# A change to a kernel

A Trainium2 kernel in raw Bass. Each change is traced through the code before it is run; then its result is given, and at the end why.

## The inputs

From the reference program:

~~~python
kernel_name = 'mk_xattn_ffn_d1_seqx_r4_7d5f06'
~~~

The reference program's inputs, by name, type and shape:

~~~text
x: float32 [32, 256, 256]
ctx_1024: float32 [32, 256, 256]
mask_BxS2_bf0: bool [32, 256]
L0_xattn_Wq: float32 [256, 1024]
L0_xattn_Wk: float32 [256, 1024]
L0_xattn_Wv: float32 [256, 1024]
L0_xattn_Wo: float32 [1024, 256]
L0_xattn_bo: float32 [256]
L0_ffn_router_w: float32 [32, 256]
L0_ffn_router_b: float32 [32]
L0_ffn_weights1: float32 [32, 256, 64]
L0_ffn_bias1: float32 [32, 64]
L0_ffn_weights2: float32 [32, 64, 256]
L0_ffn_bias2: float32 [32, 256]
~~~

## The kernel

This version passes the check below. Parts that the changes do not touch are left out, as marked.

~~~python
import numpy as np
import concourse.bass as bass
import concourse.mybir as mybir
F32 = mybir.dt.float32
F32R = mybir.dt.float32r
BF16 = mybir.dt.bfloat16
I32 = mybir.dt.int32
U32 = mybir.dt.uint32
U8 = mybir.dt.uint8
ALU = mybir.AluOpType
ACT = mybir.ActivationFunctionType
AX = mybir.AxisListType
B, N, D, H, DH = 32, 256, 256, 16, 64
INNER = H * DH
E, FH_ = 32, 64
PAIRS = H // 2
STEPS = B * PAIRS
TOK = B * N
PAGE = 128
PAGES = (TOK - (E - 1) + PAGE - 1) // PAGE + (E - 1)
ROW = 260
C_MEAN, C_RSTD, C_ID, C_EXP = 256, 257, 258, 259
GRP = 5
NRT, NFW, NFX, NFO = 24, 3, 4, 8
NFH = 3
NGRP = PAGES // GRP
PRE0 = -(-(E + 1) // GRP)
ROUND = 1.5 * 2.0 ** 23 * PAGE
WARM = 15
PG = 15
FLT_MAX = float(np.finfo(np.float32).max)
EPS = 1e-5
ITEMS = [("v", 1, 0), ("xT", 0, 1), ("v", 2, 0), ("v", 3, 0), None, ("v", 0, 1), ("x2T", 0, -1), None]
AHEAD = 3
SPLIT_ROWS = B - 2
K_LG = 15
SLOTS = 4
NXR = 3
FIRST, LAST = -13, STEPS + 20
def later(b):
    return 5 if b < SPLIT_ROWS - 1 else 2 if b < SPLIT_ROWS else 0
def items_of(i):
    row, k = i // PAIRS, i % PAIRS
    out = []
    if 0 <= i + AHEAD < STEPS:
        out.append(("qk", (i + AHEAD) // PAIRS, (i + AHEAD) % PAIRS))
    if i == -1:
        out.append(("v", 0, 0))
    elif ITEMS[k] and i != -3:
        kind, idx, ahead = ITEMS[k]
        out.append((kind, row + ahead, idx))
    out += [("lg", b, 0) for b in range(B) if i == PAIRS * b + K_LG + later(b)]
    return [it for it in out if 0 <= it[1] < B]
def attention_ffn_kernel(nc, x, ctx, mask, wq, wk, wv, wo, bo, rwt, rb, w1, w2, b1, out):
# ... lines 55 to 60 left out
    with ExitStack() as c:
        def sb(name, shape, dt=F32):
            return c.enter_context(nc.sbuf_tensor(name, shape, dt))
        def sem(name):
            return c.enter_context(nc.semaphore(name))
        pages = nc.dram_tensor("pages", [PAGES * PAGE, ROW], F32, kind="Internal").ap()
        pages_g = pages.rearrange("(g p) c -> p g c", p=128)
        with nc.sbuf_tensor("wqkv", [128, 6, 2, INNER], F32R) as WW:
            W = {n: [WW[:, 2 * k + part, :, :] for part in range(2)] for k, n in enumerate("qkv")}
        EW = sb("ew", [128, E, 2 * FH_ + D])
        WO = (sb("woh", [128, PAIRS, D], F32R), sb("wol", [128, PAIRS, D], F32R))
        RWT = sb("rwt", [128, 2, E])
        RB = sb("rb", [128, 2, E])
        BO = sb("bo", [128, 2, D])
# ... lines 75 to 82 left out
        X = sb("x", [128, 2, 2, D])
        CT = sb("ct", [128, 2, 2, N])
        XBO = sb("xbo", [128, 2, 2, D])
        XH = sb("xh", [128, 2, D])
        XT = (sb("xth", [128, 2, 2, N], F32R), sb("xtl", [128, 2, 2, N], F32R))
        CTT = (sb("ctth", [128, 2, 2, N], F32R), sb("cttl", [128, 2, 2, N], F32R))
        QK = sb("qk", [128, SLOTS, 4, N], F32R)
        HD = sb("hd", [128, SLOTS, 2, 128 + 2 * N], F32R)
        KD = sb("kd", [128, SLOTS, 2, N], F32R)
        V = sb("v", [128, 2, 2, INNER])
        PBT = sb("pbt", [128, 2, 2, 2, 386])
        PB, PT = PBT[:, 0, :, :, :], PBT[:, 1, :, :, :]
        OT = (sb("oth", [128, 2, N], F32R), sb("otl", [128, 2, N], F32R))
        MK = sb("mk", [128, 2, N], U8)
        MF = sb("mf", [128, N])
        MN = sb("mn", [128, N])
        M = sb("m", [128, 2, 384])
        DG = sb("dg", [128, 2, 128])
        dgr = sb("dgr", [128, 1])
        dg4 = sb("dg4", [128, 2, 2, 2])
        st1, mv1, ve1, rs1 = sb("st1", [128, 2, 6]), sb("mv1", [128, 2, 2]), sb("ve1", [128, 2]), sb("rs1", [128, 2])
        st2, ve2 = sb("st2", [128, 2, 6]), sb("ve2", [128, 2])
        nm, sm, rc = (sb(n, [128, 2, 4]) for n in ("nm", "sm", "rc"))
        sd = sb("sd", [128, 2, 4])
        XR = sb("xr", [128, NXR, 2, ROW])
        XX = sb("xx", [128, 2, 2, D])
        XH2, X2T = XX[:, 0, :, :], XX[:, 1, :, :]
        LG = sb("lg", [128, 2, E])
        LS = sb("ls", [128, 2, E])
        X2P = sb("x2p", [128, 3, 2, N], BF16)
        RWP = sb("rwp", [128, 2, 3, E], BF16)
# ... lines 114 to 117 left out
        OH = sb("oh", [128, 2, E], BF16)
        RK = sb("rk", [128, 2, E])
# ... lines 120 to 131 left out
        xr_flat = XR[:, :, :, :].rearrange("p a t c -> p (a t c)")
        xx_flat = XX[:, :, :, :].rearrange("p a t d -> p (a t d)")
        def parts(a, n, count, at=0):
            return [a[:, at + j * n:at + (j + 1) * n] for j in range(count)]
        RT = parts(v_flat, ROW, 15) + parts(pbt_flat, ROW, NRT - 15)
        FX = parts(xx_flat, D, 4)
        FXT, FHT = parts(x_flat, D, 2), parts(x_flat, 128, NFH, 2 * D)
        FW = parts(ct_flat, 3 * FH_, NFW)
        B1 = xbo_flat[:, 0:E]
        FO = [MF[:, :], MN[:, :], DG[:, :, :].rearrange("p j n -> p (j n)")] + parts(M[:, :, :].rearrange("p j n -> p (j n)"), D, 3) + parts(XH[:, :, :].rearrange("p t d -> p (t d)"), D, 2)
        PIECES = [("q", 0, 128), ("k", 0, 128), ("q", 128, 512), ("k", 128, 512), ("v", 0, 512), ("q", 512, 1024), ("k", 512, 1024),
                  ("v", 512, 1024), ("o", 0, 4), ("o", 4, 8)]
        STG = [v_flat[:, 0:256], v_flat[:, 256:512], v_flat[:, 512:1280], v_flat[:, 1280:2048], pbt_flat[:, 0:1024], xr_flat[:, 0:1024],
               xx_flat[:, :], pbt_flat[:, 1544:2568], v_flat[:, 2048:3072], v_flat[:, 3072:4096]]
        def piece(k, part):
            n, c0, c1 = PIECES[k]
            if n == "o":
                return STG[k].rearrange("p (c n) -> p c n", n=D), WO[part][:, c0:c1, :]
            return STG[k].rearrange("p (c n) -> p c n", c=2), W[n][part][:, :, c0:c1]
        PS = c.enter_context(nc.psum_tensor("ps", [128, 8, 512], F32))
        B_S, B_PT, B_O, B_WO, B_IT = 0, 2, 4, 5, 6
        B_H, B_Y = 2, 4
        SCORES = ((B_S + 1, 0, 1, 1), (B_S, 0, 0, 0), (B_S, 128, 1, 0), (B_S, N, 0, 1))
        RKP = PS[:, B_O, 320:320 + 3 * E]
        l_w = [sem(f"l_w{k}") for k in range(len(PIECES))]
        l_qk = [sem(f"l_qk{j}") for j in range(SLOTS)]
        l_c = [sem(f"l_c{j}") for j in range(5)]
        l_x, l_ct, l_mk = ([sem(f"{n}{j}") for j in range(2)] for n in ("l_x", "l_ct", "l_mk"))
        l_pre = [sem(f"l_pre{k}") for k in range(NGRP - PRE0 + 1)]
        w_lo = [sem(f"w_lo{k}") for k in range(len(PIECES))]
        p_s, p_it, p_pt, p_pv, p_wo, p_rk = (sem(n) for n in ("p_s", "p_it", "p_pt", "p_pv", "p_wo", "p_rk"))
        a_w, a_ex, a_pt, a_oh, a_xt, a_ct, a_qk, a_v, a_x2t = (
            sem(n) for n in ("a_w", "a_ex", "a_pt", "a_oh", "a_xt", "a_ct", "a_qk", "a_v", "a_x2t"))
        (v_c, v_mx, v_rc, v_pn, v_ol, v_xt, v_st, v_xh, v_dg, v_x2, v_s2, v_xh2, v_lg, v_oh, v_cn, v_pg, v_ad, v_t, v_ql, v_fx, v_m8, v_mi, v_ex, v_ls) = (
            sem(n) for n in ("v_c", "v_mx", "v_rc", "v_pn", "v_ol", "v_xt", "v_st", "v_xh", "v_dg", "v_x2", "v_s2", "v_xh2",
                             "v_lg", "v_oh", "v_cn", "v_pg", "v_ad", "v_t", "v_ql", "v_fx", "v_m8", "v_mi", "v_ex", "v_ls"))
        g_c, g_rs, g_xb, g_m, g_r2, g_id, g_t, g_kd, g_ct, g_rw, g_p = (
            sem(n) for n in ("g_c", "g_rs", "g_xb", "g_m", "g_r2", "g_id", "g_t", "g_kd", "g_ct", "g_rw", "g_p"))
        g_sc = [[sem(f"g_sc{j}{t}") for t in range(2)] for j in range(NXR)]
        f_rt = [sem(f"f_rt{j}") for j in range(NRT)]
        f_w = [sem(f"f_w{j}") for j in range(3)]
        f_o = [sem(f"f_o{j}") for j in range(NFO)]
        fv_x, fp_t, fa_t, fa_w, fp_h, fa_h, fp_y, fv_o, fv_1 = (
            sem(n) for n in ("fv_x", "fp_t", "fa_t", "fa_w", "fp_h", "fa_h", "fp_y", "fv_o", "fv_1"))
        def flat(a):
            return a.rearrange("p c n -> p (c n)")
        def bank_of(it):
            return B_IT + seq[it] % 2
        def step_of(b, k):
            return PAIRS * b + k + (later(b) if k >= K_LG else 0)
        def row_at(i, k):
            for b in range(B):
                if step_of(b, k) == i:
                    return b
        def first_row_of(g):
            return max(0, -(-(GRP * g - E) // 2))
        def fill_step(g):
            return 2 * g + 4 if g < PRE0 else PAIRS * first_row_of(g) + 8
        SPLITS = {-8: (0, 1), -7: (2,), -6: (3,), -2: (4,), -1: (5, 6), 0: (7,), 2: (8,), 4: (9,)}
        DVE_SPLITS = 5
        K_ST1, K_RS1, K_XH = -11, -9, -8
        K_LOAD, K_CT, K_M, K_DG, K_XB = -16, -8, -6, -1, -3
        K_X2, K_RS2, K_XH2, K_RK, K_PG, K_ADDR = 11, 11, 13, 18, 19, 22
        K_SPLIT = (14, 15, 16, 17, 17)
        block = c.enter_context(nc.Block())
        @block.sync
        def _(sp):
            def load_x(b):
                if b >= 2:
                    sp.wait_ge(v_xh, 2 * (b - 1))
                    sp.wait_ge(g_xb, b - 1)
                sp.dma_start(X[:, b % 2, :, :], x_v[b]).then_inc(l_x[b % 2], 16)
            def load_context(b):
                if b >= 2:
                    sp.wait_ge(g_ct, b - 1)
                sp.dma_start(CT[:, b % 2, :, :], c_v[b]).then_inc(l_ct[b % 2], 16)
            def load_mask(b):
                if b >= 2:
                    sp.wait_ge(g_m, 4 * (b - 1))
                sp.dma_start(MK[:, b % 2, :], mask[b].partition_broadcast(128)).then_inc(l_mk[b % 2], 16)
# ... lines 212 to 225 left out
            def weights(k):
                n, c0, c1 = PIECES[k]
                src = {"q": wq, "k": wk, "v": wv, "o": wo}[n].rearrange("(c p) n -> p c n", p=128)
                sp.dma_start(piece(k, 0)[0], src[:, c0:c1, :] if n == "o" else src[:, :, c0:c1]).then_inc(l_w[k], 16)
# ... lines 230 to 284 left out
        def _(pe):
# ... lines 286 to 305 left out
            def transpose_x(it):
                b, bank = it[1], PS[:, bank_of(it), :]
                bank_free(it)
                pe.wait_ge(v_xh, 2 * (b + 1))
                for ch in range(2):
                    for t in range(2):
                        ins = pe.transpose(bank[:, ch * 256 + t * 128:ch * 256 + t * 128 + 128],
                                           XH[:, t, ch * 128:ch * 128 + 128], ident[:, :])
                ins.then_inc(p_it, 1)
# ... lines 315 to 337 left out
            def values_of_context(it):
                _, b, idx = it
                j, t, half, bank = b % 2, idx % 2, idx // 2, PS[:, bank_of(it), :]
                bank_free(it)
                if b == 0 and idx in (0, 2):
                    pe.wait_ge(w_lo[4 if idx == 0 else 7], 1)
                for ch in range(2):
                    (ch_hi, ch_lo), cols = [a[:, j, ch, t * 128:t * 128 + 128] for a in CTT], slice(half * 512, half * 512 + 512)
                    pe.matmul(bank, ch_hi, W["v"][0][:, ch, cols], start=ch == 0, stop=False)
                    pe.matmul(bank, ch_hi, W["v"][1][:, ch, cols], start=False, stop=False)
                    ins = pe.matmul(bank, ch_lo, W["v"][0][:, ch, cols], start=False, stop=ch == 1)
                ins.then_inc(p_it, 1)
            def transpose_x2(it):
                b, bank = it[1], PS[:, bank_of(it), :]
                bank_free(it)
                pe.wait_ge(v_xh2, 2 * (b + 1))
                for ch in range(2):
                    for t in range(2):
                        ins = pe.transpose(bank[:, ch * 256 + t * 128:ch * 256 + t * 128 + 128],
                                           XH2[:, t, ch * 128:ch * 128 + 128], ident[:, :])
                ins.then_inc(p_it, 1)
# ... lines 359 to 381 left out
            def item(it):
                if it[0] == "qk":
                    queries_keys(it)
                elif it[0] == "v":
                    values_of_context(it)
                elif it[0] == "xT":
                    transpose_x(it)
                elif it[0] == "x2T":
                    transpose_x2(it)
                else:
                    route(it)
            def scores(i):
                j = i % SLOTS
                def second(h, dst):
                    pe.matmul(dst, HD[:, j, h, 0:128], HD[:, j, h, 128:128 + N], start=True, stop=False)
                    return pe.matmul(dst, HD[:, j, h, 0:128], HD[:, j, h, 128 + N:], start=False, stop=True)
                pe.wait_ge(l_qk[j], 128 * (i // SLOTS + 1))
                if i >= 1:
                    pe.wait_ge(v_mx, 4 * i)
                second(1, PS[:, B_S + 1, 0:N]).then_inc(p_s, 1)
                for n, (q, k) in enumerate(((0, 0), (0, 1), (3, 0))):
                    pe.matmul(PS[:, B_S, 0:N], QK[:, j, q, 0:128], KD[:, j, k, :], start=n == 0, stop=n == 2)
                second(0, PS[:, B_S, N:2 * N]).then_inc(p_s, 1)
            def transposes(i):
                pe.wait_ge(v_pn, 2 * i + 2)
                for h in range(2):
                    if i >= 1:
                        pe.wait_ge(a_pt, 2 * (i - 1) + h + 1)
                    for k in range(3):
                        ins = pe.transpose(PS[:, B_PT + h, k * 128 + k // 2:k * 128 + k // 2 + 128],
                                           PB[:, i % 2, h, k * 128:k * 128 + 128], ident[:, :])
                    ins.then_inc(p_pt, 1)
            def ranks_of(b):
                done = min(step_of(b, K_RK) - 2, STEPS)
                pe.wait_ge(v_oh, 2 * (b + 1))
                pe.wait_ge(a_oh, done)
                pe.wait_ge(v_ol, done)
                pe.matmul(RKP[:, 0:E], tri[:, :], OH[:, 0, :], start=True, stop=True)
                pe.matmul(RKP[:, E:2 * E], tri[:, :], OH[:, 1, :], start=True, stop=False)
                pe.matmul(RKP[:, E:2 * E], ones[:, :], OH[:, 0, :], start=False, stop=True)
                pe.matmul(RKP[:, 2 * E:3 * E], ones[:, :], OH[:, 0, :], start=True, stop=False)
                pe.matmul(RKP[:, 2 * E:3 * E], ones[:, :], OH[:, 1, :], start=False, stop=True).then_inc(p_rk, 1)
            def values(i):
                b, p = divmod(i, PAIRS)
                j = b % 2
                if i >= 1:
                    pe.wait_ge(a_oh, i)
                    pe.wait_ge(v_ol, i)
                ranked = row_at(i + 1, K_RK)
                if ranked is not None:
                    pe.wait_ge(v_cn, 2 * (ranked + 1))
                pe.wait_ge(a_pt, 2 * i + 2)
                if i == 0:
                    pe.wait_ge(v_c, 6)
                if p in (0, 4):
                    pe.wait_ge(a_v, 4 * b + (2 if p == 0 else 4))
                for k in range(2):
                    for h in range(2):
                        col = (2 * p + h) * 64
                        ins = pe.matmul(PS[64 * h:64 * h + 64, B_O, 128 * k:N + 1], V[:, j, k, col:col + 64],
                                        PT[:, i % 2, h, 257 * k:257 + 129 * k], start=k == 0, stop=k == 1)
                ins.then_inc(p_pv, 1)
            def project(i):
                b, p = divmod(i, PAIRS)
                if b == 0 and p in (0, 4):
                    pe.wait_ge(w_lo[8 + p // 4], 1)
                if i == STEPS - 1:
                    pe.wait_ge(a_oh, i + 1)
                    pe.wait_ge(v_ol, i + 1)
                if p == 0 and b >= 1:
                    pe.wait_ge(v_x2, b)
                for t in range(2):
                    (oh, ol), (wh, wl) = [a[:, i % 2, t * 128:t * 128 + 128] for a in OT], [w[:, p, :] for w in WO]
                    dst = PS[:, B_WO, t * D:t * D + D]
                    pe.matmul(dst, oh, wh, start=p == 0 and t == 0, stop=False, skip_group_check=True)
                    pe.matmul(dst, oh, wl, start=False, stop=False, skip_group_check=True)
                    ins = pe.matmul(dst, ol, wh, start=False, stop=p == PAIRS - 1, skip_group_check=True)
                ins.then_inc(p_wo, 1)
            def keep_warm(n):
                for _ in range(n):
                    pe.matmul(PS[:, B_S, :], XT[0][:, 0, 0, 0:128], XT[0][:, 0, :, :], start=True, stop=True)
            for i in range(FIRST, LAST):
                its = items_of(i)
                if i == STEPS + 3:
                    pe.wait_ge(v_mx, 4 * STEPS)
                    keep_warm(15)
                if i in (0, 1):
# ... lines 469 to 487 left out
            def f_expert(j):
                pe.wait_ge(f_rt[j % NRT], 16 * (j // NRT + 1))
                experts[j] = pe.value_load(RT[j % NRT][0:1, C_EXP:C_EXP + 1].bitcast(I32), min_val=0, max_val=E - 1)
            def f_transposes(j):
                pe.wait_ge(fv_x, j + 1)
                for ch in range(2):
                    ins = pe.transpose(PS[:, j % 2, ch * 128:ch * 128 + 128], FX[j % NFX][:, ch * 128:ch * 128 + 128], ident[:, :])
                ins.then_inc(fp_t, 1)
            def f_hidden(j):
                pe.wait_ge(fa_t, j + 1)
                pe.wait_ge(fa_w, j + 1)
                for ch in range(2):
                    ins = pe.matmul(PS[:, B_H + j % 2, 0:128], FW[j % NFW][:, ch * FH_:ch * FH_ + 2 * FH_],
                                    FXT[j % 2][:, ch * 128:ch * 128 + 128], start=ch == 0, stop=ch == 1)
                ins.then_inc(fp_h, 1)
            def f_out(j):
                if j == 0:
                    pe.wait_ge(f_w[1], 16)
                pe.wait_ge(fa_h, j + 1)
                if j >= 2:
                    pe.wait_ge(fv_o, j - 1)
                pe.matmul(PS[:, B_Y + j % 2, 0:D], FHT[j % NFH][0:FH_ + 1, :],
                          EW[0:FH_ + 1, bass.ds(experts[j], 1), 2 * FH_:].rearrange("p e n -> p (e n)"), start=True, stop=True).then_inc(fp_y, 1)
# ... lines 511 to 522 left out
        def _(act):
            def split(k):
                act.wait_ge(l_w[k], 16)
                src, hi = piece(k, 0)
                act.copy(hi, src).then_inc(a_w, 1)
            def evacuate(it):
                kind, b, idx = it
                j, bank = b % 2, PS[:, bank_of(it), :]
                if kind == "xT":
                    act.wait_ge(p_it, seq[it] + 1)
                    act.copy(flat(XT[0][:, j, :, :]), bank).then_inc(a_xt, 1)
                elif kind == "qk":
                    i = PAIRS * b + idx
                    act.wait_ge(p_it, seq[it] + 1)
                    if i >= SLOTS:
                        act.wait_ge(p_s, 2 * (i - SLOTS + 1))
                    act.copy(QK[:, i % SLOTS, 0:2, :].rearrange("p s n -> p (s n)"), bank).then_inc(a_qk, 1)
                elif kind == "v":
                    t, half = idx % 2, idx // 2
# ... lines 542 to 545 left out
                    elif b == 1 and idx == 0:
                        act.wait_ge(w_lo[8], 1)
                        act.wait_ge(w_lo[9], 1)
                    act.copy(V[:, j, t, half * 512:half * 512 + 512], bank).then_inc(a_v, 1)
                elif kind == "x2T":
                    act.wait_ge(p_it, seq[it] + 1)
                    if 1 <= b <= SPLIT_ROWS:
                        act.wait_ge(g_p, 5 * b)
                    act.copy(flat(X2T[:, :, :]), bank).then_inc(a_x2t, 1)
            def context_high(b):
                act.wait_ge(l_ct[b % 2], 16 * (b // 2 + 1))
                if b >= 2:
                    act.wait_ge(p_it, max(seq[("qk", b - 2, PAIRS - 1)], seq[("v", b - 2, 3)]) + 1)
                act.copy(flat(CTT[0][:, b % 2, :, :]), flat(CT[:, b % 2, :, :])).then_inc(a_ct, 1)
            def out_high(k):
                act.wait_ge(v_fx, k + 1)
                if k >= 2:
                    act.wait_ge(p_wo, k - 1)
                act.copy(OT[0][:, k % 2, :], PS[:, B_O, 0:N]).then_inc(a_oh, 1)
            def exponentials(i):
                if i >= 2:
                    act.wait_ge(v_rc, 2 * (i - 1))
                for n, (_bank, _at, h, qb) in enumerate(SCORES):
                    q, buf = 2 * h + qb, PB[:, i % 2, h, qb * 128:128 + 256 * qb]
                    act.wait_ge(v_mx, 4 * i + n + 1)
                    act.activation(buf, buf, ACT.Exp, bias=nm[:, i % 2, q:q + 1], scale=-1.0,
                                   accum_out=sm[:, i % 2, q:q + 1]).then_inc(a_ex, 1)
            def transposed(k):
                if k == 0:
                    act.wait_ge(w_lo[7], 1)
                for h in range(2):
                    act.wait_ge(p_pt, 2 * k + h + 1)
                    if h == 0 and k >= 2:
                        act.wait_ge(p_pv, k - 1)
                    act.copy(PT[:, k % 2, h, 0:385], PS[:, B_PT + h, 0:385]).then_inc(a_pt, 1)
            for i in range(FIRST, LAST):
                its = items_of(i)
# ... lines 583 to 600 left out
            def f_expert(j):
                act.wait_ge(f_rt[j % NRT], 16 * (j // NRT + 1))
                experts[j] = act.value_load(RT[j % NRT][0:1, C_EXP:C_EXP + 1].bitcast(I32), min_val=0, max_val=E - 1)
            def f_w1(j):
                if j == 0:
                    act.wait_ge(f_w[0], 16)
                if j >= NFW:
                    act.wait_ge(fp_h, j - NFW + 1)
                act.copy(FW[j % NFW][:, 0:2 * FH_], EW[:, bass.ds(experts[j], 1), 0:2 * FH_].rearrange("p e n -> p (e n)")).then_inc(fa_w, 1)
            def f_relu(j):
                if j == 0:
                    act.wait_ge(f_w[2], 16)
                act.wait_ge(fp_h, j + 1)
                if j >= NFH:
                    act.wait_ge(fp_y, j - NFH + 1)
                act.activation(FHT[j % NFH][0:FH_, :], PS[0:FH_, B_H + j % 2, 0:128], ACT.Relu, scale=1.0,
                               bias=B1[0:FH_, bass.ds(experts[j], 1)]).then_inc(fa_h, 1)
            def f_xt(j):
                act.wait_ge(fp_t, j + 1)
                if j >= 2:
                    act.wait_ge(fp_h, j - 1)
                act.copy(FXT[j % 2], PS[:, j % 2, 0:D]).then_inc(fa_t, 1)
# ... lines 623 to 636 left out
        def _(dve):
            dve.memset(ones[:, :], 1.0).then_inc(v_c, 1)
            dve.memset(cnt[:, :, :], 0.0).then_inc(v_c, 1)
            dve.memset(incl[:, :, :], 0.0).then_inc(v_c, 1)
            dve.memset(PS[:, B_PT:B_PT + 2, 256:257], 0.0).then_inc(v_c, 1)
            dve.memset(dg4[:, :, :, 1:2], 0.0).then_inc(v_c, 1)
            def split_low(k):
                dve.wait_ge(a_w, k + 1)
                src, hi = piece(k, 0)
                dve.tensor_tensor(piece(k, 1)[1], src, hi.bitcast(F32), ALU.subtract).then_inc(w_lo[k], 1)
            def qk_low(it):
                i = PAIRS * it[1] + it[2]
                dve.wait_ge(a_qk, i + 1)
                dve.tensor_tensor(QK[:, i % SLOTS, 3:1:-1, :], PS[:, bank_of(it), :].rearrange("p (s n) -> p s n", s=2),
                                  QK[:, i % SLOTS, 0:2, :].bitcast(F32), ALU.subtract).then_inc(v_ql, 1)
            def x_low(it):
                b = it[1]
                hi, lo = [flat(t[:, b % 2, :, :]) for t in XT]
                dve.wait_ge(a_xt, b + 1)
                dve.tensor_tensor(lo, PS[:, bank_of(it), :], hi.bitcast(F32), ALU.subtract).then_inc(v_xt, 1)
            def stats1(b, t):
                if t == 0:
                    dve.wait_ge(l_x[b % 2], 16 * (b // 2 + 1))
                    if b >= 1:
                        dve.wait_ge(v_xh, 2 * b)
                dve.bn_stats(st1[:, t, :], X[:, b % 2, t, :]).then_inc(v_st, 1)
            def moments1(b):
                for t in range(2):
                    dve.wait_ge(v_st, 4 * b + t + 1)
                    dve.bn_aggr(mv1[:, t, :], st1[:, t, :]).then_inc(v_st, 1)
            def norm1(b):
                dve.wait_ge(g_rs, 2 * (b + 1))
                dve.wait_ge(v_st, 4 * (b + 1))
                if b >= 1:
                    dve.wait_ge(p_it, seq[("xT", b - 1, 0)] + 1)
                for t in range(2):
                    dve.tensor_scalar(XH[:, t, :], X[:, b % 2, t, :], mv1[:, t, 0:1], rs1[:, t:t + 1],
                                      ALU.subtract, ALU.mult).then_inc(v_xh, 1)
            def degenerate(b):
                j = b % 2
                dve.wait_ge(g_m, 4 * (b + 1))
                if b >= 2:
                    dve.wait_ge(v_fx, PAIRS * (b - 1))
                dve.tensor_tensor_scan(DG[:, j, :], MF[:, 0:128], MF[:, 0:128], 1.0, ALU.mult, ALU.min).then_inc(v_dg, 1)
                dve.tensor_reduce(dgr[:, :], M[:, j, 0:128], AX.X, ALU.max).then_inc(v_dg, 1)
                dve.wait_ge(v_dg, 3 * b + 2)
                dve.tensor_scalar(dg4[:, j, :, 0], dgr[:, 0:1].to_broadcast([128, 2]),
                                  -FLT_MAX, float(N - 128), ALU.is_equal, ALU.mult).then_inc(v_dg, 1)
            def masked(i):
                b = i // PAIRS
                if i == 0:
                    dve.wait_ge(w_lo[4], 1)
                if i >= 2:
                    dve.wait_ge(p_pt, 2 * (i - 1))
                for n, (bank, at, h, qb) in enumerate(SCORES):
                    q, s, width = 2 * h + qb, slice(qb * 128, 128 + 256 * qb), 128 + 128 * qb
                    if n < 2:
                        dve.wait_ge(p_s, 2 * i + n + 1)
                    dve.tensor_tensor_reduce(out=PB[:, i % 2, h, s], in0=PS[:, bank, at:at + width], in1=M[:, b % 2, s], scale=-0.125,
                                             scalar=FLT_MAX, op0=ALU.add, op1=ALU.min, accum_out=nm[:, i % 2, q:q + 1]).then_inc(v_mx, 1)
            def normalise(i):
                b, j = i // PAIRS, i % 2
                dve.wait_ge(a_ex, 4 * i + 4)
                if i % PAIRS == 0:
                    dve.wait_ge(v_dg, 3 * (b + 1))
                dve.tensor_tensor(sd[:, j, :], sm[:, j, :], dg4[:, b % 2, :, :].rearrange("p h q -> p (h q)"), ALU.add).then_inc(v_rc, 1)
                dve.wait_ge(v_rc, 2 * i + 1)
                if i >= 2:
                    dve.wait_ge(v_pn, 2 * (i - 1))
                dve.reciprocal(rc[:, j, :], sd[:, j, :]).then_inc(v_rc, 1)
                dve.wait_ge(v_rc, 2 * i + 2)
                recs = rc[:, j, :].rearrange("p (h q) -> p h q", q=2)
                for qb in range(2):
                    buf = PB[:, j, :, qb * 128:128 + 256 * qb]
                    dve.tensor_tensor(buf, buf, recs[:, :, qb:qb + 1].to_broadcast([128, 2, 128 + 128 * qb]), ALU.mult).then_inc(v_pn, 1)
            def mean_rows(k):
                dve.wait_ge(p_pv, k + 1)
                dve.scalar_tensor_tensor(PS[:, B_O, 0:128], DG[:, k // PAIRS % 2, :], PS[:, B_O, N:N + 1], PS[:, B_O, 0:128],
                                         ALU.mult, ALU.add).then_inc(v_fx, 1)
            def o_low(k):
                dve.wait_ge(a_oh, k + 1)
                dve.tensor_tensor(OT[1][:, k % 2, :], PS[:, B_O, 0:N], OT[0][:, k % 2, :].bitcast(F32), ALU.subtract).then_inc(v_ol, 1)
            def residual(b):
                j = b % NXR
                dve.wait_ge(p_wo, PAIRS * (b + 1))
                dve.wait_ge(g_xb, b + 1)
                if b >= NXR:
                    dve.wait_ge(g_sc[j][0], 16 * (b // NXR))
                    dve.wait_ge(g_sc[j][1], 16 * (b // NXR))
                if b == 0:
                    dve.wait_ge(w_lo[5], 1)
                dve.tensor_tensor(XR[:, j, :, 0:D], PS[:, B_WO, :].rearrange("p (t d) -> p t d", t=2), XBO[:, b % 2, :, :],
                                  ALU.add).then_inc(v_x2, 1)
            def stats2(b):
                dve.wait_ge(v_x2, b + 1)
                for t in range(2):
                    dve.bn_stats(st2[:, t, :], XR[:, b % NXR, t, 0:D]).then_inc(v_s2, 1)
            def moments2(b):
                for t in range(2):
                    dve.wait_ge(v_s2, 4 * b + t + 1)
                    dve.bn_aggr(XR[:, b % NXR, t, C_MEAN:C_RSTD + 1], st2[:, t, :]).then_inc(v_s2, 1)
            def norm2(b):
                j = b % NXR
                dve.wait_ge(g_r2, 2 * (b + 1))
                dve.wait_ge(v_s2, 4 * (b + 1))
                if b == 0:
                    dve.wait_ge(w_lo[6], 1)
                else:
                    dve.wait_ge(p_it, seq[("x2T", b - 1, 0)] + 1)
                for t in range(2):
                    dve.tensor_scalar(XH2[:, t, :], XR[:, j, t, 0:D], XR[:, j, t, C_MEAN:C_MEAN + 1], XR[:, j, t, C_RSTD:C_RSTD + 1],
                                      ALU.subtract, ALU.mult).then_inc(v_xh2, 1)
            def logits(b):
                it = ("lg", b, 0)
# ... lines 751 to 754 left out
                if b < SPLIT_ROWS:
                    dve.tensor_reduce(LS[:, :, :], PS[:, bank_of(it), 0:6 * E].rearrange("p (t c e) -> p t e c", t=2, c=3), AX.X,
                                      ALU.add).then_inc(v_ls, 1)
                    dve.wait_ge(v_ls, b + 1)
                    dve.tensor_tensor(LG[:, :, :], LS[:, :, :], RB[:, :, :], ALU.add).then_inc(v_lg, 1)
                else:
                    dve.tensor_tensor(LG[:, :, :], PS[:, bank_of(it), 0:2 * E].rearrange("p (t e) -> p t e", t=2), RB[:, :, :],
                                      ALU.add).then_inc(v_lg, 1)
            def greatest(b):
                dve.wait_ge(v_lg, b + 1)
                for t in range(2):
                    dve.max(mx8[:, t, :], LG[:, t, :]).then_inc(v_m8, 1)
            def expert(b):
                dve.wait_ge(v_m8, 2 * (b + 1))
                for t in range(2):
                    dve.max_index(ix8[:, t, :], mx8[:, t, :], LG[:, t, :]).then_inc(v_mi, 1)
            def expert_out(b):
                dve.wait_ge(v_mi, 2 * (b + 1))
                if b >= 1:
                    dve.wait_ge(v_oh, 2 * b)
                dve.tensor_copy(ixf[:, :], ix8[:, :, 0]).then_inc(v_ex, 1)
                dve.tensor_copy(XR[:, b % NXR, :, C_EXP].bitcast(I32), ix8[:, :, 0]).then_inc(v_ex, 1)
            def one_hot(b):
                dve.wait_ge(v_ex, 2 * (b + 1))
                if b >= 1:
                    dve.wait_ge(v_ad, b)
                    dve.wait_ge(p_rk, b)
                for t in range(2):
                    dve.tensor_scalar(OH[:, t, :], iota[:, :], ixf[:, t:t + 1], None, ALU.is_equal).then_inc(v_oh, 1)
            def ranks(b):
                dve.wait_ge(p_rk, b + 1)
                dve.wait_ge(p_pv, min(step_of(b, K_RK) - 1, STEPS))
                if b >= 1:
                    dve.wait_ge(v_pg, PG * b)
                old, new = cnt[:, b % 2, :], cnt[:, (b + 1) % 2, :]
                dve.tensor_tensor(RK[:, :, :], RKP[:, 0:2 * E].rearrange("p (t e) -> p t e", t=2),
                                  old.unsqueeze(1).to_broadcast([128, 2, E]), ALU.add).then_inc(v_cn, 1)
                dve.tensor_tensor(new, RKP[:, 2 * E:3 * E], old, ALU.add).then_inc(v_cn, 1)
            def two(a):
                return a[:, :].unsqueeze(1).to_broadcast([128, 2, E])
            def new_rows(b):
                dve.wait_ge(v_cn, 2 * b + 2)
                dve.scalar_tensor_tensor(pg_d[:, :], cnt[:, (b + 1) % 2, :], (PAGE - 1) / 2, lim[:, :], ALU.add, ALU.subtract).then_inc(v_pg, 1)
                dve.tensor_tensor(pg_g[:, :, :], RK[:, :, :], two(lim), ALU.is_ge).then_inc(v_pg, 1)
                dve.tensor_tensor(pg_a0[:, :, :], RK[:, :, :], two(off), ALU.add).then_inc(v_pg, 1)
            def new_pages(b):
                dve.wait_ge(v_pg, PG * b + 1)
                dve.tensor_scalar(need_t[:, :], pg_d[:, :], ROUND, ROUND, ALU.add, ALU.subtract).then_inc(v_pg, 1)
            def hand_out(b):
                dve.wait_ge(v_pg, PG * b + 4)
                dve.tensor_tensor_scan(incl[:, b % 2, :], onesf[:, :], need_t[:, :], incl[:, (b + 1) % 2, E - 1:E], ALU.mult, ALU.add).then_inc(v_pg, 1)
                dve.tensor_tensor(pg_nl[:, :], need_t[:, :], lo[:, :], ALU.add).then_inc(v_pg, 1)
            def shift(b):
                dve.wait_ge(v_pg, PG * b + 6)
                dve.tensor_tensor(pg_D[:, :], incl[:, b % 2, :], pg_nl[:, :], ALU.subtract).then_inc(v_pg, 1)
            def moved(b):
                dve.wait_ge(v_pg, PG * b + 7)
                dve.tensor_tensor(pg_gd[:, :, :], pg_g[:, :, :], two(pg_D), ALU.mult).then_inc(v_pg, 1)
            def place(b):
                dve.wait_ge(v_pg, PG * b + 8)
                dve.tensor_tensor(pg_a[:, :, :], pg_a0[:, :, :], pg_gd[:, :, :], ALU.add).then_inc(v_pg, 1)
            def select(b):
                dve.wait_ge(v_pg, PG * b + 9)
                for t in range(2):
                    dve.tensor_tensor_reduce(out=pg_s[:, t, :], in0=OH[:, t, :], in1=pg_a[:, t, :], scale=1.0, scalar=0.0,
                                             op0=ALU.mult, op1=ALU.add, accum_out=adr[:, t:t + 1]).then_inc(v_pg, 1)
            def addresses(b):
                dve.wait_ge(v_pg, PG * b + 11)
                if b >= 2:
                    dve.wait_ge(g_sc[(b - 2) % NXR][0], 16 * ((b - 2) // NXR + 1))
                    dve.wait_ge(g_sc[(b - 2) % NXR][1], 16 * ((b - 2) // NXR + 1))
                dve.tensor_copy(adri[:, b % 2, :], adr[:, :]).then_inc(v_ad, 1)
                dve.scalar_tensor_tensor(pg_nD[:, :], need_t[:, :], 0.0, pg_D[:, :], ALU.is_gt, ALU.mult).then_inc(v_pg, 1)
                dve.tensor_tensor(lim[:, :], lim[:, :], need_t[:, :], ALU.add).then_inc(v_pg, 1)
            def update(b):
                dve.wait_ge(v_pg, PG * b + 12)
                dve.tensor_tensor(off[:, :], off[:, :], pg_nD[:, :], ALU.add).then_inc(v_pg, 1)
                dve.tensor_tensor(lo[:, :], pg_nl[:, :], pg_nD[:, :], ALU.add).then_inc(v_pg, 1)
            dve.wait_ge(g_c, 13)
            dve.wait_ge(v_c, 5)
            for i in range(FIRST, LAST):
                its = items_of(i)
                for k in SPLITS.get(i, ()):
                    if k < DVE_SPLITS:
                        split_low(k)
                if i == 0:
                    qk_low(its[0])
                    its = []
                if i == 1:
                    dve.wait_ge(w_lo[7], 1)
                    dve.memset(PT[:, :, :, 385:386], 1.0 / N).then_inc(v_c, 1)
                if (b := row_at(i, K_PG)) is not None:
                    ranks(b)
                if 0 <= i - 3 < STEPS:
                    mean_rows(i - 3)
                if 0 <= i < STEPS:
                    masked(i)
                if 0 <= i - 3 < STEPS:
                    o_low(i - 3)
                if (b := row_at(i, K_ST1 + 2)) is not None:
                    moments1(b)
                if (b := row_at(i, K_XH)) is not None:
                    norm1(b)
                if (b := row_at(i, K_DG)) is not None:
                    degenerate(b)
                if (b := row_at(i, K_X2)) is not None:
                    residual(b)
                    stats2(b)
# ... lines 863 to 904 left out
            def f_norm(j):
                dve.wait_ge(f_rt[j % NRT], 16 * (j // NRT + 1))
                if j >= NFX:
                    dve.wait_ge(fp_t, j - NFX + 1)
                r = RT[j % NRT]
                dve.tensor_scalar(FX[j % NFX], r[:, 0:D], r[:, C_MEAN:C_MEAN + 1], r[:, C_RSTD:C_RSTD + 1],
                                  ALU.subtract, ALU.mult).then_inc(fv_x, 1)
            def f_final(j):
                dve.wait_ge(fp_y, j + 1)
                if j >= NFO:
                    dve.wait_ge(f_o[j % NFO], 16 * (j // NFO))
                dve.scalar_tensor_tensor(FO[j % NFO], PS[:, B_Y + j % 2, 0:D], 0.0, RT[j % NRT][:, 0:D],
                                         ALU.max, ALU.add).then_inc(fv_o, 1)
# ... lines 918 to 928 left out
        def _(gp):
# ... lines 930 to 947 left out
            def split_low(k):
                gp.wait_ge(a_w, k + 1)
                src, hi = piece(k, 0)
                gp.tensor_tensor(piece(k, 1)[1], src, hi.bitcast(F32), ALU.subtract).then_inc(w_lo[k], 1)
            def rstd1(b):
                gp.wait_ge(v_st, 4 * (b + 1))
                if b >= 1:
                    gp.wait_ge(v_xh, 2 * b)
                gp.tensor_scalar(ve1[:, :], mv1[:, :, 1], EPS, None, ALU.add).then_inc(g_t, 1)
                gp.wait_ge(g_t, b + 1)
                gp.tensor_tensor(rs1[:, :], ve1[:, :], mhalf[:, :], ALU.pow).then_inc(g_rs, 2)
                gp.wait_ge(g_rs, 2 * (b + 1))
            def context_low(b):
                hi, lo = [flat(t[:, b % 2, :, :]) for t in CTT]
                gp.wait_ge(a_ct, b + 1)
                gp.tensor_tensor(lo, flat(CT[:, b % 2, :, :]), hi.bitcast(F32), ALU.subtract).then_inc(g_ct, 1)
            def split_router():
                gp.wait_ge(l_c[2], 16)
                gp.tensor_copy(RWP[:, :, 0, :], RWT[:, :, :]).then_inc(g_rw, 1)
                gp.wait_ge(g_rw, 1)
                gp.tensor_tensor(rw_rest[:, :, :], RWT[:, :, :], RWP[:, :, 0, :], ALU.subtract).then_inc(g_rw, 1)
                gp.wait_ge(g_rw, 2)
                gp.tensor_copy(RWP[:, :, 1, :], rw_rest[:, :, :]).then_inc(g_rw, 1)
                gp.wait_ge(g_rw, 3)
                gp.tensor_tensor(rw_rest[:, :, :], rw_rest[:, :, :], RWP[:, :, 1, :], ALU.subtract).then_inc(g_rw, 1)
                gp.wait_ge(g_rw, 4)
                gp.tensor_copy(RWP[:, :, 2, :], rw_rest[:, :, :]).then_inc(g_rw, 1)
                gp.wait_ge(g_rw, 5)
            def split_x2(b, n):
                if n == 0:
                    gp.wait_ge(a_x2t, b + 1)
                    if b >= 1:
                        gp.wait_ge(p_it, seq[("lg", b - 1, 0)] + 1)
                else:
                    gp.wait_ge(g_p, 5 * b + n)
                x2, part = flat(X2T[:, :, :]), flat(X2P[:, n // 2, :, :])
                if n % 2:
                    gp.tensor_tensor(x2, x2, part, ALU.subtract).then_inc(g_p, 1)
                else:
                    gp.tensor_copy(part, x2).then_inc(g_p, 1)
            def x_bias(b):
                if b == 0:
                    gp.wait_ge(l_c[0], 16)
                    gp.wait_ge(l_c[1], 16)
                gp.wait_ge(l_x[b % 2], 16 * (b // 2 + 1))
                if b >= 2:
                    gp.wait_ge(v_x2, b - 1)
                gp.tensor_tensor(XBO[:, b % 2, :, :], X[:, b % 2, :, :], BO[:, :, :], ALU.add).then_inc(g_xb, 1)
            def mask_tile(b):
                j = b % 2
                gp.wait_ge(l_mk[j], 16 * (b // 2 + 1))
                if b >= 1:
                    gp.wait_ge(v_dg, 3 * b)
                if b >= 2:
                    gp.wait_ge(v_mx, 4 * PAIRS * (b - 1))
                gp.tensor_copy(MF[:, :], MK[:, j, :]).then_inc(g_m, 1)
                gp.wait_ge(g_m, 4 * b + 1)
                gp.tensor_scalar(MN[:, :], MF[:, :], -FLT_MAX, None, ALU.mult).then_inc(g_m, 1)
                gp.wait_ge(g_m, 4 * b + 2)
                gp.affine_select(M[:, j, 0:128], MN[:, 0:128], [[-1, 128]], ALU.is_ge, -FLT_MAX, base=0,
                                 channel_multiplier=1).then_inc(g_m, 1)
                gp.affine_select(M[:, j, 128:384], MN[:, :], [[-1, 256]], ALU.is_ge, -FLT_MAX, base=128,
                                 channel_multiplier=1).then_inc(g_m, 1)
                gp.wait_ge(g_m, 4 * b + 4)
            def rstd2(b):
                j = b % NXR
                gp.wait_ge(v_s2, 4 * (b + 1))
                gp.tensor_scalar(ve2[:, :], XR[:, j, :, C_RSTD], EPS, None, ALU.add).then_inc(g_r2, 1)
                gp.wait_ge(g_r2, 2 * b + 1)
                gp.tensor_tensor(XR[:, j, :, C_RSTD], ve2[:, :], mhalf[:, :], ALU.pow).then_inc(g_r2, 1)
                gp.iota(XR[:, j, :, C_ID].bitcast(I32), [[128, 2]], base=N * b, channel_multiplier=1).then_inc(g_id, 1)
            def dispatch(b):
                gp.wait_ge(v_ad, b + 1)
                gp.wait_ge(g_id, b + 1)
                if b == 0:
                    gp.wait_ge(l_pre[0], 16 * PRE0)
                for g in range(PRE0, NGRP):
                    if first_row_of(g) == b:
                        gp.wait_ge(l_pre[g - PRE0 + 1], 16)
                for t in range(2):
                    gp.indirect_dma_start(pages[:, :], bass.IndirectOffsetOnAxis(adri[:, b % 2, t:t + 1], 0), XR[:, b % NXR, t, :], None,
                                          bounds_check=PAGES * PAGE - 1, oob_is_err=False).then_inc(g_sc[b % NXR][t], 16)
            for i in range(FIRST, LAST):
                if i == PAIRS:
                    split_router()
                if i == K_M:
                    gp.memset(KD[:, :, :, :].bitcast(F32), 0.0).then_inc(g_kd, 1)
                for k in SPLITS.get(i, ()):
                    if k >= DVE_SPLITS:
                        split_low(k)
                if (b := row_at(i, K_RS1)) is not None:
                    rstd1(b)
                if (b := row_at(i, K_CT)) is not None:
# ... lines 1041 to 1057 left out
_OUTS = [((B, N, D), "float32")]
def kernel(x, ctx_1024, mask_BxS2_bf0, L0_xattn_Wq, L0_xattn_Wk, L0_xattn_Wv, L0_xattn_Wo, L0_xattn_bo, L0_ffn_router_w,
# ... lines 1060 to 1071 left out
    for name, a in given.items():
        a = _np.ascontiguousarray(a)
        arrays[f"in_{name}_dram"] = a
        args.append(nc.dram_tensor(f"in_{name}_dram", a.shape, _mybir.dt.from_np(a.dtype), kind="ExternalInput").ap())
    for i, (shape, dtype) in enumerate(_OUTS):
        args.append(nc.dram_tensor(f"out_{i}_dram", shape, _mybir.dt.from_np(_np.dtype(dtype)), kind="ExternalOutput").ap())
# ... lines 1078 to 1081 left out
~~~

## The check

Each version is built for the chip and then run in the instruction-level simulator with its race detector on. The run must end, and the outputs must be finite and agree with the reference within bounds. A version can fail by a data race, a semaphore race, a deadlock, NaN or inf, wrong values, a read of memory that it has not written, or a refusal by the build. The simulator fills memory that was never written with NaN and refuses most reads of bytes that still belong to an earlier tile.

## Change 1, to the kernel above

~~~diff
--- before.py
+++ after.py
@@ -92,10 +92,10 @@
         V = sb("v", [128, 2, 2, INNER])
         PBT = sb("pbt", [128, 2, 2, 2, 386])
         PB, PT = PBT[:, 0, :, :, :], PBT[:, 1, :, :, :]
+        OR = sb("or", [128, 2, N + 1])
         OT = (sb("oth", [128, 2, N], F32R), sb("otl", [128, 2, N], F32R))
         MK = sb("mk", [128, 2, N], U8)
         MF = sb("mf", [128, N])
-        MN = sb("mn", [128, N])
         M = sb("m", [128, 2, 384])
         DG = sb("dg", [128, 2, 128])
         dgr = sb("dgr", [128, 1])
@@ -138,7 +138,7 @@
         FXT, FHT = parts(x_flat, D, 2), parts(x_flat, 128, NFH, 2 * D)
         FW = parts(ct_flat, 3 * FH_, NFW)
         B1 = xbo_flat[:, 0:E]
-        FO = [MF[:, :], MN[:, :], DG[:, :, :].rearrange("p j n -> p (j n)")] + parts(M[:, :, :].rearrange("p j n -> p (j n)"), D, 3) + parts(XH[:, :, :].rearrange("p t d -> p (t d)"), D, 2)
+        FO = [MF[:, :], OR[:, 0, 0:D], DG[:, :, :].rearrange("p j n -> p (j n)")] + parts(M[:, :, :].rearrange("p j n -> p (j n)"), D, 3) + parts(XH[:, :, :].rearrange("p t d -> p (t d)"), D, 2)
         PIECES = [("q", 0, 128), ("k", 0, 128), ("q", 128, 512), ("k", 128, 512), ("v", 0, 512), ("q", 512, 1024), ("k", 512, 1024),
                   ("v", 512, 1024), ("o", 0, 4), ("o", 4, 8)]
         STG = [v_flat[:, 0:256], v_flat[:, 256:512], v_flat[:, 512:1280], v_flat[:, 1280:2048], pbt_flat[:, 0:1024], xr_flat[:, 0:1024],
@@ -162,11 +162,11 @@
         p_s, p_it, p_pt, p_pv, p_wo, p_rk = (sem(n) for n in ("p_s", "p_it", "p_pt", "p_pv", "p_wo", "p_rk"))
         a_w, a_ex, a_pt, a_oh, a_xt, a_ct, a_qk, a_v, a_x2t = (
             sem(n) for n in ("a_w", "a_ex", "a_pt", "a_oh", "a_xt", "a_ct", "a_qk", "a_v", "a_x2t"))
-        (v_c, v_mx, v_rc, v_pn, v_ol, v_xt, v_st, v_xh, v_dg, v_x2, v_s2, v_xh2, v_lg, v_oh, v_cn, v_pg, v_ad, v_t, v_ql, v_fx, v_m8, v_mi, v_ex, v_ls) = (
-            sem(n) for n in ("v_c", "v_mx", "v_rc", "v_pn", "v_ol", "v_xt", "v_st", "v_xh", "v_dg", "v_x2", "v_s2", "v_xh2",
-                             "v_lg", "v_oh", "v_cn", "v_pg", "v_ad", "v_t", "v_ql", "v_fx", "v_m8", "v_mi", "v_ex", "v_ls"))
-        g_c, g_rs, g_xb, g_m, g_r2, g_id, g_t, g_kd, g_ct, g_rw, g_p = (
-            sem(n) for n in ("g_c", "g_rs", "g_xb", "g_m", "g_r2", "g_id", "g_t", "g_kd", "g_ct", "g_rw", "g_p"))
+        (v_c, v_mx, v_rc, v_pn, v_xt, v_st, v_xh, v_dg, v_x2, v_s2, v_xh2, v_lg, v_oh, v_cn, v_pg, v_ad, v_t, v_ql, v_m8, v_mi, v_ex, v_ls) = (
+            sem(n) for n in ("v_c", "v_mx", "v_rc", "v_pn", "v_xt", "v_st", "v_xh", "v_dg", "v_x2", "v_s2", "v_xh2",
+                             "v_lg", "v_oh", "v_cn", "v_pg", "v_ad", "v_t", "v_ql", "v_m8", "v_mi", "v_ex", "v_ls"))
+        g_c, g_rs, g_xb, g_m, g_r2, g_id, g_t, g_kd, g_ct, g_rw, g_p, g_fx, g_oh, g_ol = (
+            sem(n) for n in ("g_c", "g_rs", "g_xb", "g_m", "g_r2", "g_id", "g_t", "g_kd", "g_ct", "g_rw", "g_p", "g_fx", "g_oh", "g_ol"))
         g_sc = [[sem(f"g_sc{j}{t}") for t in range(2)] for j in range(NXR)]
         f_rt = [sem(f"f_rt{j}") for j in range(NRT)]
         f_w = [sem(f"f_w{j}") for j in range(3)]
@@ -415,7 +415,6 @@
                 done = min(step_of(b, K_RK) - 2, STEPS)
                 pe.wait_ge(v_oh, 2 * (b + 1))
                 pe.wait_ge(a_oh, done)
-                pe.wait_ge(v_ol, done)
                 pe.matmul(RKP[:, 0:E], tri[:, :], OH[:, 0, :], start=True, stop=True)
                 pe.matmul(RKP[:, E:2 * E], tri[:, :], OH[:, 1, :], start=True, stop=False)
                 pe.matmul(RKP[:, E:2 * E], ones[:, :], OH[:, 0, :], start=False, stop=True)
@@ -426,7 +425,6 @@
                 j = b % 2
                 if i >= 1:
                     pe.wait_ge(a_oh, i)
-                    pe.wait_ge(v_ol, i)
                 ranked = row_at(i + 1, K_RK)
                 if ranked is not None:
                     pe.wait_ge(v_cn, 2 * (ranked + 1))
@@ -445,9 +443,8 @@
                 b, p = divmod(i, PAIRS)
                 if b == 0 and p in (0, 4):
                     pe.wait_ge(w_lo[8 + p // 4], 1)
-                if i == STEPS - 1:
-                    pe.wait_ge(a_oh, i + 1)
-                    pe.wait_ge(v_ol, i + 1)
+                pe.wait_ge(g_oh, i + 1)
+                pe.wait_ge(g_ol, i + 1)
                 if p == 0 and b >= 1:
                     pe.wait_ge(v_x2, b)
                 for t in range(2):
@@ -558,10 +555,10 @@
                     act.wait_ge(p_it, max(seq[("qk", b - 2, PAIRS - 1)], seq[("v", b - 2, 3)]) + 1)
                 act.copy(flat(CTT[0][:, b % 2, :, :]), flat(CT[:, b % 2, :, :])).then_inc(a_ct, 1)
             def out_high(k):
-                act.wait_ge(v_fx, k + 1)
+                act.wait_ge(p_pv, k + 1)
                 if k >= 2:
-                    act.wait_ge(p_wo, k - 1)
-                act.copy(OT[0][:, k % 2, :], PS[:, B_O, 0:N]).then_inc(a_oh, 1)
+                    act.wait_ge(g_ol, k - 1)
+                act.copy(OR[:, k % 2, :], PS[:, B_O, 0:N + 1]).then_inc(a_oh, 1)
             def exponentials(i):
                 if i >= 2:
                     act.wait_ge(v_rc, 2 * (i - 1))
@@ -676,7 +673,7 @@
                 j = b % 2
                 dve.wait_ge(g_m, 4 * (b + 1))
                 if b >= 2:
-                    dve.wait_ge(v_fx, PAIRS * (b - 1))
+                    dve.wait_ge(g_fx, PAIRS * (b - 1))
                 dve.tensor_tensor_scan(DG[:, j, :], MF[:, 0:128], MF[:, 0:128], 1.0, ALU.mult, ALU.min).then_inc(v_dg, 1)
                 dve.tensor_reduce(dgr[:, :], M[:, j, 0:128], AX.X, ALU.max).then_inc(v_dg, 1)
                 dve.wait_ge(v_dg, 3 * b + 2)
@@ -709,13 +706,6 @@
                 for qb in range(2):
                     buf = PB[:, j, :, qb * 128:128 + 256 * qb]
                     dve.tensor_tensor(buf, buf, recs[:, :, qb:qb + 1].to_broadcast([128, 2, 128 + 128 * qb]), ALU.mult).then_inc(v_pn, 1)
-            def mean_rows(k):
-                dve.wait_ge(p_pv, k + 1)
-                dve.scalar_tensor_tensor(PS[:, B_O, 0:128], DG[:, k // PAIRS % 2, :], PS[:, B_O, N:N + 1], PS[:, B_O, 0:128],
-                                         ALU.mult, ALU.add).then_inc(v_fx, 1)
-            def o_low(k):
-                dve.wait_ge(a_oh, k + 1)
-                dve.tensor_tensor(OT[1][:, k % 2, :], PS[:, B_O, 0:N], OT[0][:, k % 2, :].bitcast(F32), ALU.subtract).then_inc(v_ol, 1)
             def residual(b):
                 j = b % NXR
                 dve.wait_ge(p_wo, PAIRS * (b + 1))
@@ -845,12 +835,8 @@
                     dve.memset(PT[:, :, :, 385:386], 1.0 / N).then_inc(v_c, 1)
                 if (b := row_at(i, K_PG)) is not None:
                     ranks(b)
-                if 0 <= i - 3 < STEPS:
-                    mean_rows(i - 3)
                 if 0 <= i < STEPS:
                     masked(i)
-                if 0 <= i - 3 < STEPS:
-                    o_low(i - 3)
                 if (b := row_at(i, K_ST1 + 2)) is not None:
                     moments1(b)
                 if (b := row_at(i, K_XH)) is not None:
@@ -1002,11 +988,12 @@
                     gp.wait_ge(v_mx, 4 * PAIRS * (b - 1))
                 gp.tensor_copy(MF[:, :], MK[:, j, :]).then_inc(g_m, 1)
                 gp.wait_ge(g_m, 4 * b + 1)
-                gp.tensor_scalar(MN[:, :], MF[:, :], -FLT_MAX, None, ALU.mult).then_inc(g_m, 1)
+                gp.tensor_scalar(M[:, j, 128:384], MF[:, :], -FLT_MAX, None, ALU.mult).then_inc(g_m, 1)
                 gp.wait_ge(g_m, 4 * b + 2)
-                gp.affine_select(M[:, j, 0:128], MN[:, 0:128], [[-1, 128]], ALU.is_ge, -FLT_MAX, base=0,
+                gp.affine_select(M[:, j, 0:128], M[:, j, 128:256], [[-1, 128]], ALU.is_ge, -FLT_MAX, base=0,
                                  channel_multiplier=1).then_inc(g_m, 1)
-                gp.affine_select(M[:, j, 128:384], MN[:, :], [[-1, 256]], ALU.is_ge, -FLT_MAX, base=128,
+                gp.wait_ge(g_m, 4 * b + 3)
+                gp.affine_select(M[:, j, 128:384], M[:, j, 128:384], [[-1, 256]], ALU.is_ge, -FLT_MAX, base=128,
                                  channel_multiplier=1).then_inc(g_m, 1)
                 gp.wait_ge(g_m, 4 * b + 4)
             def rstd2(b):
@@ -1027,7 +1014,19 @@
                 for t in range(2):
                     gp.indirect_dma_start(pages[:, :], bass.IndirectOffsetOnAxis(adri[:, b % 2, t:t + 1], 0), XR[:, b % NXR, t, :], None,
                                           bounds_check=PAGES * PAGE - 1, oob_is_err=False).then_inc(g_sc[b % NXR][t], 16)
+            def out_split(k):
+                raw, j = OR[:, k % 2, :], k // PAIRS % 2
+                gp.wait_ge(a_oh, k + 1)
+                gp.scalar_tensor_tensor(raw[:, 0:128], DG[:, j, :], raw[:, N:N + 1], raw[:, 0:128], ALU.mult, ALU.add).then_inc(g_fx, 1)
+                gp.wait_ge(g_fx, k + 1)
+                if k >= 2:
+                    gp.wait_ge(p_wo, k - 1)
+                gp.tensor_copy(OT[0][:, k % 2, :], raw[:, 0:N]).then_inc(g_oh, 1)
+                gp.wait_ge(g_oh, k + 1)
+                gp.tensor_tensor(OT[1][:, k % 2, :], raw[:, 0:N], OT[0][:, k % 2, :].bitcast(F32), ALU.subtract).then_inc(g_ol, 1)
             for i in range(FIRST, LAST):
+                if 0 <= i - 3 < STEPS:
+                    out_split(i - 3)
                 if i == PAIRS:
                     split_router()
                 if i == K_M:
~~~

### Trace

1. The diff, in order.
- SBUF: `OR` [128, 2, 257] is added, `MN` is removed, and `FO[1]` becomes `OR[:, 0, 0:D]`.
- Semaphores: `v_ol` and `v_fx` go; `g_fx`, `g_oh` and `g_ol` arrive.
- PE: `ranks_of` and `values` lose their `v_ol` waits. `project` now waits on `g_oh` and `g_ol` for every step.
- ACT: `out_high` waits on `p_pv` and `g_ol`, and copies bank 4 (`B_O`) columns 0:257 into `OR`.
- DVE: `degenerate` waits on `g_fx`. `mean_rows` and `o_low` disappear with their calls.
- GpSimd: `mask_tile` works in place in `M`. `out_split` is added at the head of each step.

2. Resources. SBUF grows by 2056 - 1024 = 1032 bytes per partition, which is small, and the total cannot be formed. Semaphores lose two and gain three. With `PAGES` 95, `NGRP` 19 and `PRE0` 7, the named ones come to 149, below the 256 that the Trainium skill's overview gives.

3. Are the new operands legal? `out_split` touches `OR`, `DG` and `OT`, all in SBUF, so the rule that GpSimd cannot access PSUM is kept. The scalar `raw[:, N:N + 1]` is [128, 1]. The hi part is written as F32R and read back through `.bitcast(F32)`, and the kernel's GpSimd `split_low` already produces F32R output. ACT may read PSUM and write SBUF. No refusal follows from these lines.

4. Is `OR` written before it is read, and is it safe to reuse? For k=0, ACT waits `p_pv` 1 and writes slot 0; GpSimd waits `a_oh` 1. Column 256 exists, because `values` writes `128 * k:N + 1` for both k. For k=2, ACT waits `g_ol` 1, the last read of slot 0 by `out_split(0)`. For k=255 it waits `g_ol` 254, from `out_split(253)`, the last user of slot 1. Closed.

5. Same-engine dependencies in `out_split`. The in-place update raises `g_fx` to k+1 and is waited for before the copy. The copy raises `g_oh` to k+1 and is waited for before the subtraction. The Q7 cores are therefore not relied on to order themselves. `OT` slot k%2 is reused after `p_wo` k-1, which is `project(k-2)`. `project(k)` waits for both halves. At k=0, 100 and 255 the targets are 1, 101 and 256.

6. Is `DG` ready for GpSimd, which has no `v_dg` wait there? For k=8b, `normalise(8b)` waits `v_dg, 3 * (b + 1)` before `v_pn`. PE transposes wait `v_pn`, ACT raises `a_pt`, `values` raises `p_pv`, ACT raises `a_oh`, and GpSimd waits for that. The chain orders it. In reverse, `degenerate(2)` waits `g_fx` 8, which covers k=0..7, all readers of row 0's half. `degenerate(31)` waits 240, covering k up to 239. Closed both ways.

7. `mask_tile`. For b=0 the counts are 1, 2, 3 and 4, as before. The product fills `M[:, j, 128:384]`. The first select reads 128:256 and writes 0:128. `g_m, 4 * b + 3` holds the second select until that read is over. The second has identical input and output patterns. For b=2, the first write to `M` slot 0 follows `v_mx` 32, so row 0's masked reads are done; `v_dg` 6 covers the reduction. Closed.

8. Could moving work to GpSimd close a cycle? `out_split(k)` is at step k+3. `residual(b)`, at step 8b+11, needs `p_wo` 8b+8, whose last input is `out_split(8b+7)` at GpSimd step 8b+10, before `rstd2(b)` can need `v_s2`. Weight piece 9 is subtracted at step 4 after `out_split(1)`, while its ACT consumer belongs to item `("v", 1, 0)` issued at step 5. `degenerate(b)` at 8b-1 needs `out_split(8b-9)` at 8b-6. No cycle appears in the printed lines.

9. Tail aliases. `FO[1]` is written after `fp_y`; PE reaches `f_out` after `project(255)` waited `g_ol` 256. That also covers the GpSimd reads of `DG` behind `FO[2]`. Bank 4 reuse as `B_Y` follows the same wait.

10. Who uses bank 4 now? PE writes through `values` and `ranks_of`; ACT reads columns 0:257; DVE reads `RKP` at columns 320:416. The columns are disjoint, but all lie in one 2 KiB bank and the same quadrants. PE writes against ACT reads: `values(i)` waits `a_oh` i. For b=0, `ranks_of` waits `a_oh` 21, closing outputs 0..20. Losing `v_ol` here is sound, since DVE no longer reads the output columns.

11. DVE against ACT in that bank. `step_of(0, 18)` is 23, so `ranks(0)` runs at DVE step 24. Its waits are `p_rk` 1 and `p_pv` 22. It then reads `RKP` twice. `out_high(21)` waits exactly `p_pv` 22 and `g_ol` 20, then reads bank 4. Both become eligible on the completion of `values(21)`. Is another edge left? Formerly `out_high(21)` waited `v_fx` 22, raised by `mean_rows(21)`, which DVE issued after `ranks(0)`. That edge is gone. `g_ol` 20 comes from `out_split(19)` and leads back only to older outputs. `values(22)` waits `v_cn` 2, which guards the next PE write, not this ACT read. In the other direction `ranks` has no `a_oh` wait: `p_rk` 1 carries only `a_oh` 21, not 22.

12. Could program order on ACT supply the edge? If `exponentials(24)` preceded `out_high(21)`, its `v_mx` wait would put ACT behind `masked(24)` and so behind `ranks(0)`. The ACT loop body is left out, so that placement is not shown. The removed code put `mean_rows` before `masked` and `o_low` after it, which fits `out_high` running between them, before the exponentials. The printed waits alone leave the pair unordered.

13. Is read against read a fault? The Trainium skill's PSUM page says that ScalarE-read with VectorE-read on one bank × quadrant raises `PSUM_COLLISION`, disjoint columns included, and calls for guards by bank. A middle row repeats it: b=10 gives step 103, with both sides on `p_pv` 102. For b=31 the clamp gives `p_pv` 256, but `residual(31)` at step 259 has already waited `p_wo` 256, which carries `a_oh` 256, so the last row is ordered.

14. Weighing. Arithmetic, buffer reuse and the new GpSimd chain close. The remaining fault is the bank 4 overlap of `ranks` on DVE with `out_high` on ACT, first possible at row 0 around step 24. It is possible rather than certain, since the ACT loop order and the checker's treatment of two reads are not visible. The forecast is a PSUM bank conflict, with a pass as the alternative.

Verdict before the run: it fails with a data race (chance of passing: 36 in 100).

### Result

The version was refused by the build.

~~~text
ValueError: I-35995: Engine Pool is invalid for TensorScalarPtr instruction. Must be DVE. A scalar_tensor_tensor runs only on the Vector engine (DVE), and the compiler refuses the program. Use nc.vector.scalar_tensor_tensor
  line 1077, in kernel: attention_ffn_kernel(nc, *args)
  line 914, in attention_ffn_kernel: @block.gpsimd
  line 1029, in _: out_split(i - 3)
  line 1020, in out_split: gp.scalar_tensor_tensor(raw[:, 0:128], DG[:, j, :], raw[:, N:N + 1], raw[:, 0:128], ALU.mult, ALU.add).then_inc(g_fx, 1)
~~~

## Trying a fix

The build refuses `gp.scalar_tensor_tensor` in `out_split`: the message gives line 1020 as the call and names TensorScalarPtr as DVE-only. The change moved the DVE operation of `mean_rows` to GpSimd; the old form was legal because DVE issued it. It is the only such GpSimd call printed. A repair needs a multiply, a counted wait and an add. `tensor_tensor` with a broadcast column avoids pointer scalars, and `OT[1]` slot k%2 can hold the product once `p_wo` k-1 has passed. Two increments make the `g_fx` targets 2k+1 and 2k+2, so `degenerate` must wait for twice its count. Step 11 also leaves `ranks` and `out_high` unordered in bank 4; `ranks(0)` needs `a_oh` 22, which one DVE wait supplies.

~~~diff
--- before.py
+++ after.py
@@ -674,5 +674,5 @@
                 dve.wait_ge(g_m, 4 * (b + 1))
                 if b >= 2:
-                    dve.wait_ge(g_fx, PAIRS * (b - 1))
+                    dve.wait_ge(g_fx, 2 * PAIRS * (b - 1))
                 dve.tensor_tensor_scan(DG[:, j, :], MF[:, 0:128], MF[:, 0:128], 1.0, ALU.mult, ALU.min).then_inc(v_dg, 1)
                 dve.tensor_reduce(dgr[:, :], M[:, j, 0:128], AX.X, ALU.max).then_inc(v_dg, 1)
@@ -775,4 +775,5 @@
                 dve.wait_ge(p_rk, b + 1)
                 dve.wait_ge(p_pv, min(step_of(b, K_RK) - 1, STEPS))
+                dve.wait_ge(a_oh, min(step_of(b, K_RK) - 1, STEPS))
                 if b >= 1:
                     dve.wait_ge(v_pg, PG * b)
@@ -1018,8 +1019,11 @@
                 raw, j = OR[:, k % 2, :], k // PAIRS % 2
                 gp.wait_ge(a_oh, k + 1)
-                gp.scalar_tensor_tensor(raw[:, 0:128], DG[:, j, :], raw[:, N:N + 1], raw[:, 0:128], ALU.mult, ALU.add).then_inc(g_fx, 1)
-                gp.wait_ge(g_fx, k + 1)
                 if k >= 2:
                     gp.wait_ge(p_wo, k - 1)
+                mean = OT[1][:, k % 2, 0:128].bitcast(F32)
+                gp.tensor_tensor(mean, DG[:, j, :], raw[:, N:N + 1].to_broadcast([128, 128]), ALU.mult).then_inc(g_fx, 1)
+                gp.wait_ge(g_fx, 2 * k + 1)
+                gp.tensor_tensor(raw[:, 0:128], raw[:, 0:128], mean, ALU.add).then_inc(g_fx, 1)
+                gp.wait_ge(g_fx, 2 * k + 2)
                 gp.tensor_copy(OT[0][:, k % 2, :], raw[:, 0:N]).then_inc(g_oh, 1)
                 gp.wait_ge(g_oh, k + 1)
~~~

Both replacements are plain `tensor_tensor` calls on SBUF, a form GpSimd already uses, and no SBUF is added. The product is read before the low part overwrites it. `degenerate(2)` now waits `g_fx` 16. The new `a_oh` wait depends on `values(21)` and `out_split(19)`, neither of which needs `ranks(0)`, so a cycle is unlikely. Remaining risks are the F32 view of an F32R tile, left-out uses of the removed semaphores or `MN`, and hidden ordering lost with `mean_rows`. A pass is favoured. Chance of passing: 77 in 100.

The patched version was refused by the build.

~~~text
DOES NOT COMPILE: [INTERNAL_ERROR] [NCC_INLA001] Unhandled exception with message: === BIR verification failed ===
Reason: Instruction output is consumed by FP32r matmult I-3362 but is not rounded to FP32r
Instruction: I-36027
Opcode: TensorTensor
Instruction Source: (TensorTensor: I-36027)Source Kernel "kernel:"File "kernel.py",line 1024
Output index: 0
Argument AP:
Access Pattern: [[512,128],[1,128]]
Offset: 0
Memory Location: {otl}@SB<0,195744>(128x2048)#Internal DebugInfo: <otl||[128, 2, 256]>
[cut]
~~~

### A second try, on top of the first

The Pool refusal is gone, but the first patch fell short: it made an illegal scratch choice. The message names a TensorTensor at line 1024 whose output is offset 0 of `otl`, 128 columns per partition. That is the multiply into `mean`, slot 0 of `OT[1]` seen as F32. `OT[1]` is an F32R tile and the `ol` operand of `project`, so the verifier counts the product as a matmul input that was not rounded, although the subtraction overwrites it later. Rounding the product would spoil the mean term. It needs F32 storage that no F32R matmul reads, so `mean` gets a tile of [128, 128]. One buffer suffices: the add of output k raises `g_fx` to 2k+2 and is waited for before the multiply of output k+1. The message is cut after its first frames.

~~~diff
--- before.py
+++ after.py
@@ -94,4 +94,5 @@
         PB, PT = PBT[:, 0, :, :, :], PBT[:, 1, :, :, :]
         OR = sb("or", [128, 2, N + 1])
+        OM = sb("om", [128, 128])
         OT = (sb("oth", [128, 2, N], F32R), sb("otl", [128, 2, N], F32R))
         MK = sb("mk", [128, 2, N], U8)
@@ -1021,5 +1022,5 @@
                 if k >= 2:
                     gp.wait_ge(p_wo, k - 1)
-                mean = OT[1][:, k % 2, 0:128].bitcast(F32)
+                mean = OM[:, :]
                 gp.tensor_tensor(mean, DG[:, j, :], raw[:, N:N + 1].to_broadcast([128, 128]), ALU.mult).then_inc(g_fx, 1)
                 gp.wait_ge(g_fx, 2 * k + 1)
~~~

`OT[1]` is then written only by the F32R subtraction, as the verifier asks, and `mean` stays in full F32. The tile adds 512 bytes per partition. `otl` starts at 195744, and the printed tiles declared after it leave several KiB below 224 KiB, though some declarations are left out. The run itself has not been reached, so a race or a stall in the moved chain could still show. The added `a_oh` wait covers the one conflict the trace found. A pass is favoured. Chance of passing: 79 in 100.

The patched version passed the check.

The run confirms that the two `tensor_tensor` calls build and the values and waits hold in the simulator; no chip ran the patched version. The patch cures the refusal and keeps the change. One wait stands earlier than it must: with `OM`, the `p_wo` wait could return to just before the copy. In `ranks` the `a_oh` wait implies the `p_pv` wait, which is now redundant. No run tested the patch without the `ranks` hunk, so the runs do not show whether the check needs it. The bank rule of step 13 asks for this order on a chip. The pass also settles the placement that step 12 left open: had ACT run `exponentials(24)` before `out_high(21)`, `ranks(0)` would wait for `out_high(21)`, which would wait behind `masked(24)` and so behind `ranks(0)`, a deadlock. Other waits in the left-out ACT loop cannot be ruled out as a source of order.

## Why change 1 failed

The deciding rule comes from the build: a `scalar_tensor_tensor` runs only on the Vector engine. In the starting kernel `mean_rows` issued it from `dve`, which kept the line legal. Shapes, memories and waits play no part.

The first try brought a second refusal with its own rule, also from the build: an arithmetic instruction, such as this TensorTensor, whose output an FP32r matmul consumes must round it to FP32r, and a later overwrite of those bytes did not satisfy the verifier. In the starting kernel `o_low` wrote `OT[1]` directly as F32R, so that tile never held an F32 intermediate.

On a chip. The build refuses this version, so no program exists and nothing reaches a chip.

The trace in hindsight. Step 3 went wrong. It ended "No refusal follows from these lines" after testing memory, scalar shape and F32R output. It never asked whether GpSimd accepts the opcode. Its precedent, `split_low`, is a `gp.tensor_tensor` and says nothing about a three-input form. In the printed starting kernel `scalar_tensor_tensor` appears only with `dve.`, in `mean_rows`, `new_rows`, `addresses` and `f_final`. That should have left the new call open as a refusal.

Steps 11 to 14 named a second fault, `ranks` against `out_high` in bank 4. The failing version was refused before it could run, so the forecast race was not tested. The patched version does not have that overlap: its `a_oh` wait is 22 for row 0, so `out_high(21)` is over first, while `values(22)` waits `v_cn` 2 and holds back `out_high(22)`. Step 13 called only the last row ordered; row 30 is too, since `ranks_of(30)` waits `a_oh` 256 and `ranks(30)` waits the `p_rk` 31 that it raises.

To carry over. When arithmetic moves from the Vector engine to GpSimd, check each opcode against those that GpSimd accepts before its operands and waits; `scalar_tensor_tensor` is refused there. If it is split in two, recount every wait on its semaphore, and keep the unrounded intermediate out of any tile that an F32R matmul reads.
